# A change to a kernel

A Trainium2 kernel in Tile for eight cores. Each change is traced through the code before it is run; then its result is given, and at the end why.

## The inputs

From the reference program:

~~~python
kernel_name = 'mk_adj_preln_d2_adj_r2_860890'
~~~

The reference program's inputs, by name, type and shape, before any split over the cores:

~~~text
x: bfloat16 [2048, 256]
adj: bfloat16 [2048, 2048]
L0_gnn_W: bfloat16 [256, 256]
L0_gnn_attn_l: bfloat16 [256, 1]
L0_gnn_attn_r: bfloat16 [256, 1]
L1_gnn_W1: bfloat16 [256, 64]
L1_gnn_W2: bfloat16 [64, 64]
L1_gnn_W3: bfloat16 [256, 64]
L1_gnn_U1: bfloat16 [2, 256, 256]
L1_gnn_U2: bfloat16 [2, 256, 256]
L1_gnn_U3: bfloat16 [2, 256, 256]
L1_gnn_gamma: bfloat16 [256]
L1_gnn_beta: bfloat16 [256]
~~~

## The kernel

This version passes the check below.

~~~python
import math
import numpy as np
import concourse.bass as bass
from concourse import mybir
from concourse.masks import make_identity
AF = mybir.ActivationFunctionType
OP = mybir.AluOpType
AX = mybir.AxisListType
ET = mybir.EngineType
bf = mybir.dt.bfloat16
f32 = mybir.dt.float32
N_BIS = 8
RANGE = math.log(20480.0)
W = 258
def input_shard_spec():
    eight = ("core_a", "core_b", "hbm")
    return {"x": (eight, None), "adj": (eight, None)}
def kernel(tc, ins, outs):
    nc = tc.nc
    V, S, G, T = nc.vector, nc.scalar, nc.gpsimd, nc.tensor
    S.preload_act_table_set("natural_log_exp_and_others")
    with (
        tc.sbuf_pool(name="p", bufs=1) as p,
        tc.sbuf_pool(name="w2", bufs=2) as w2,
        tc.psum_pool(name="pb", bufs=1) as pb,
        tc.psum_pool(name="pa", bufs=2) as pa,
    ):
        def mk(shape, dt, name):
            return p.tile(shape, dt, name=name)
        turn = [0]
        def big(shape, dt=f32):
            u = turn[0]
            turn[0] = (u + 1) % 3
            return pb.tile(shape, dt, name="big%d" % u, offset=4096 * u)
        def single(u):
            return [pb.tile([128, 512], f32, name="f%d%d" % (u, k), offset=4096 * u + 2048 * k) for k in range(2)]
        def sm(shape, dt=f32):
            return pa.tile(shape, dt, name="sm")
        as_, aall = mk([128, 4], f32, "as_"), mk([128, 8, 4], f32, "aall")
        hs, hall = mk([128, 2, W], bf, "hs"), mk([128, 8, 2, W], bf, "hall")
        xs, xall = mk([128, 2, W], bf, "xs"), mk([128, 8, 2, W], bf, "xall")
        xas, xaall = mk([128, 2, W], bf, "xas"), mk([128, 8, 2, W], bf, "xaall")
        ks = [mk([64, 256], bf, "ks%d" % s) for s in range(2)]
        kall = [mk([128, 8, 256], bf, "kall%d" % s) for s in range(2)]
        fbs, fball = mk([128, 2, 512], bf, "fbs"), mk([128, 8, 2, 512], bf, "fball")
        css, csall = mk([128, 16], f32, "css"), mk([128, 16], f32, "csall")
        os_, oall = mk([128, 2, 256], bf, "os_"), mk([128, 8, 2, 256], bf, "oall")
        shared = [t[:] for t in (aall, hall, xall, xaall, fball, csall)] + [oall[:, :, 0], oall[:, :, 1]] + [k[0:64] for k in kall]
        with (
            tc.manual_schedule(engines={ET.PE, ET.DVE, ET.Activation, ET.Pool}),
            tc.collective(replica_groups=[list(range(8))], shared_outs=shared, sems=10) as cc,
        ):
            sems = list(cc.sems)
            def gather(dst, src):
                waits.append(send(dst, src))
                wait()
            waits = []
            def wait():
                cc.wait_inc(*waits[0][:2], acquire=[waits[0][2]])
                waits.pop(0)
            def send(dst, src):
                sem = sems.pop(0)
                d = dst.rearrange("p r a b -> p r (a b)") if len(dst.shape) == 4 else dst
                s = src.rearrange("p a b -> p (a b)") if len(src.shape) == 3 else src
                n = cc.remote_dma_broadcast_einops(d, s, remote_sem=sem, repeat="R p f -> S p R f")
                return sem, n, dst
            x = mk([128, 2, 256], bf, "x")
            adj = mk([128, 2, 2048], bf, "adj")
            Ws = mk([128, 2, 256], bf, "Ws")
            alr = mk([128, 2, 2], bf, "alr")
            W1, W3 = mk([128, 2, 64], bf, "W1"), mk([128, 2, 64], bf, "W3")
            Wm2 = mk([64, 64], bf, "Wm2")
            gam, bet = mk([128, 256], bf, "gam"), mk([128, 256], bf, "bet")
            U = [mk([128, 2, 2, 256], bf, "U%d" % k) for k in range(3)]
            ld = nc.sync.dma_start
            ld(out=x[:], in_=ins["x"].rearrange("(t p) d -> p t d", p=128))
            ld(out=Ws[:], in_=ins["L0_gnn_W"].rearrange("(b p) o -> p b o", p=128))
            for k, nm in enumerate(("L0_gnn_attn_l", "L0_gnn_attn_r")):
                ld(out=alr[:, :, k:k + 1], in_=ins[nm].rearrange("(b p) o -> p b o", p=128))
            for t in range(2):
                ld(out=adj[:, t, :], in_=ins["adj"][t * 128:(t + 1) * 128, :])
            ld(out=W1[:], in_=ins["L1_gnn_W1"].rearrange("(b p) o -> p b o", p=128))
            ld(out=Wm2[:], in_=ins["L1_gnn_W2"][:, :])
            ld(out=W3[:], in_=ins["L1_gnn_W3"].rearrange("(b p) o -> p b o", p=128))
            TT = range(2)
            dum = mk([128, 512], bf, "dum")
            V.memset(dum[:], 0.0)
            idf = mk([128, 128], f32, "idf")
            idb = mk([128, 128], bf, "idb")
            idh = mk([128, N_BIS, 128], bf, "idh")
            make_identity(nc, idf[:])
            V.tensor_copy(idb[:], idf[:])
            one = mk([128, 1], bf, "one")
            neg = mk([128, 1], bf, "neg")
            sg = mk([128, 4], bf, "sg")
            kq_ = [mk([128, 4], f32, "kq%d" % k) for k in TT]
            eps = mk([128, 1], f32, "eps")
            mid = mk([128, 1], f32, "mid")
            G.memset(eps[:], 1e-5)
            G.memset(mid[:], -0.5 * RANGE)
            G.memset(one[:], 1.0)
            G.memset(neg[:], -1.0)
            for b in (sg, *kq_, as_):
                G.memset(b[:], 0.0)
            for b in (hs, xs, xas):
                G.memset(b[:, :, 256:258], 1.0)
            qT = [mk([128, 256], bf, "qT%d" % s) for s in range(2)]
            xm1 = mk([128, 2, 256], f32, "xm1")
            G.tensor_scalar(xm1[:], x[:], 1.0, None, OP.subtract)
            G.memset(kall[0][64:128], 0.0)
            G.memset(kall[0][64:65], 1.0)
            for q in qT:
                G.memset(q[64:128], 0.0)
            def warm(k, small=False):
                if k:
                    ps = sm([128, 512]) if small else big([128, 512])
                    for _ in range(k):
                        T.matmul(ps[:], lhsT=dum[:, 0:128], rhs=dum[:], start=True, stop=True)
            fill = []
            post = []
            def slot(k):
                for _ in range(k):
                    if post:
                        post.pop(0)()
                    if fill:
                        fill.pop(0)()
            def flush():
                while fill or post:
                    slot(1)
            WARM = (7, 19, 4, 0, 0, 0, 5, 3)
            warm(WARM[6])
            mv0 = mk([128, 2, 2], f32, "mv0")
            st0 = mk([128, 2, 6], f32, "st0")
            tmp0 = mk([128, 2, 256], f32, "tmp0")
            h0 = mk([128, 2, 256], bf, "h0")
            rs0 = mk([128, 2], f32, "rs0")
            WT = mk([128, 2, 256], bf, "WT")
            Wa = mk([128, 2, 2], bf, "Wa")
            h0T = mk([128, 2, 256], bf, "h0T")
            V.bn_stats(st0[:, 0, :], x[:, 0, :])
            V.bn_stats(st0[:, 1, :], x[:, 1, :])
            V.bn_aggr(mv0[:, 0, :], st0[:, 0, :])
            V.bn_aggr(mv0[:, 1, :], st0[:, 1, :])
            S.activation(rs0[:], mv0[:, :, 1], AF.Ln, bias=eps[:])
            S.activation(rs0[:], rs0[:], AF.Exp, scale=-0.5)
            psw = sm([128, 2, 2, 128], bf)
            for t in range(2):
                for b in range(2):
                    T.transpose(psw[:, b, t, :], Ws[:, t, b * 128:(b + 1) * 128], idb[:])
            warm(WARM[7])
            S.activation(WT[:], psw[:].rearrange("p b t i -> p b (t i)"), AF.Copy)
            for t in range(2):
                V.tensor_scalar(tmp0[:, t, :], x[:, t, :], mv0[:, t, 0:1], 0.0, OP.subtract, OP.max)
            pw = sm([128, 2, 2])
            for b in range(2):
                for o in range(2):
                    T.matmul(pw[:, b, :], lhsT=WT[:, o, b * 128:(b + 1) * 128], rhs=alr[:, o, :], start=o == 0, stop=o == 1)
            S.activation(Wa[:], pw[:], AF.Copy)
            ph0 = sm([128, 2, 2, 128], bf)
            for t in range(2):
                V.tensor_scalar(h0[:, t, :], tmp0[:, t, :], rs0[:, t:t + 1], None, OP.mult)
                for b in range(2):
                    T.transpose(ph0[:, b, t, :], h0[:, t, b * 128:(b + 1) * 128], idb[:])
            V.tensor_copy(h0T[:], ph0[:].rearrange("p b t i -> p b (t i)"))
            pab = big([128, 2, 512])
            pa2 = sm([128, 2])
            ph = big([128, 2, 512])
            for b in range(2):
                T.matmul(pab[:, 1, 0:256], lhsT=Wa[:, b, 1:2].to_broadcast([128, 128]), rhs=h0T[:, b, :], start=b == 0, stop=b == 1)
            for t in range(2):
                for b in range(2):
                    T.matmul(pa2[:, t:t + 1], lhsT=h0T[:, b, t * 128:(t + 1) * 128], rhs=Wa[:, b, 1:2], start=b == 0, stop=b == 1)
            V.tensor_reduce(as_[:, 2:3], pab[:, 1, 0:256], AX.X, OP.max)
            V.tensor_copy(as_[:, 0:2], pa2[:])
            waits.append(send(aall[:], as_[:]))
            for t in range(2):
                for b in range(2):
                    T.matmul(ph[:, t, 0:256], lhsT=h0T[:, b, t * 128:(t + 1) * 128], rhs=Ws[:, b, :], start=b == 0, stop=b == 1)
            V.tensor_copy(hs[:, 0, 0:256], ph[:, 0, 0:256])
            S.activation(hs[:, 1, 0:256], ph[:, 1, 0:256], AF.Copy)
            waits.append(send(hall[:], hs[:]))
            for k in range(3):
                G.dma_start(out=U[k][:], in_=ins["L1_gnn_U%d" % (k + 1)].rearrange("s (b p) o -> p s b o", p=128))
            G.dma_start(out=gam[:], in_=ins["L1_gnn_gamma"][:].partition_broadcast(128))
            G.dma_start(out=bet[:], in_=ins["L1_gnn_beta"][:].partition_broadcast(128))
            wait()
            for b in range(2):
                T.matmul(pab[:, 0, 0:256], lhsT=Wa[:, b, 0:1].to_broadcast([128, 128]), rhs=h0T[:, b, :], start=b == 0, stop=b == 1)
            a1b = mk([128, 256], f32, "a1b")
            S.activation(a1b[:], pab[:, 0, 0:256], AF.Copy)
            adjT = mk([128, 16, 256], bf, "adjT")
            psT = [None, None]
            def adjtr(g, t):
                if t == 0:
                    psT[g] = big([128, 8, 256], bf)
                for k in range(8):
                    j = 8 * g + k
                    T.transpose(psT[g][:, k, t * 128:(t + 1) * 128], adj[:, t, j * 128:(j + 1) * 128], idb[:])
            adjtr(0, 0)
            adjtr(0, 1)
            def adjev(q, eng):
                src = psT[q // 2][:, 4 * (q % 2):4 * (q % 2) + 4, :]
                if eng is V:
                    V.tensor_copy(adjT[:, 4 * q:4 * q + 4, :], src)
                else:
                    S.activation(adjT[:, 4 * q:4 * q + 4, :], src, AF.Copy)
            W1T = mk([64, 2, 128], bf, "W1T")
            W12 = mk([128, 2, 64], bf, "W12")
            psq = sm([64, 2, 128], bf)
            for b in range(2):
                T.transpose(psq[:, b, :], W1[:, b, :], idb[:])
            adjev(0, S)
            S.activation(W1T[:], psq[:], AF.Copy)
            a2x = mk([128, 1], f32, "a2x")
            bj = mk([128, 8, 2], f32, "bj")
            sp = mk([128, 256], f32, "sp")
            rj, F2 = mk([128, 16], f32, "rj"), mk([128, 16], f32, "F2")
            E2 = mk([128, 256], bf, "E2")
            V.tensor_reduce(a2x[:], aall[:, :, 2], AX.X, OP.max)
            V.tensor_scalar(sp[:], a1b[:], a2x[:], 0.0, OP.add, OP.max)
            V.tensor_scalar(bj[:], aall[:, :, 0:2], a2x[:], None, OP.subtract)
            S.activation(E2[:], sp[:], AF.Exp, scale=-0.8)
            bjf = bj[:].rearrange("p a b -> p (a b)")
            S.activation(rj[:], bjf, AF.Exp, scale=0.8)
            S.activation(F2[:], bjf, AF.Exp, scale=0.2)
            t13 = mk([128, 4, 256], bf, "t13")
            for j in (14, 15):
                G.tensor_scalar(t13[:, j - 12, :], E2[:], rj[:, j:j + 1], F2[:, j:j + 1], OP.max, OP.mult)
            wait()
            adjev(1, S)
            adjtr(1, 0)
            adjtr(1, 1)
            warm(WARM[0])
            pwq = sm([128, 2, 64])
            for b in range(2):
                T.matmul(pwq[:, b, :], lhsT=W1T[:, b, :], rhs=Wm2[:], start=True, stop=True)
            pcs = sm([128, 16])
            for j in range(16):
                for t in range(2):
                    T.matmul(pcs[:, j:j + 1], lhsT=adj[:, t, j * 128:(j + 1) * 128], rhs=one[:], start=t == 0, stop=t == 1)
            adjev(2, S)
            adjev(3, S)
            S.activation(W12[:], pwq[:], AF.Copy)
            S.activation(css[:], pcs[:], AF.Copy)
            mu = [mk([128, 16, 2, 66], bf, "mu%d" % t) for t in TT]
            sem = sems.pop(0)
            n = cc.remote_dma_broadcast_einops(csall[:], css[:], remote_sem=sem, rearrange="R p (S f) -> S p (R f)")
            cc.wait_inc(sem, n, acquire=[csall[:]])
            for n in range(N_BIS):
                G.tensor_scalar(idh[:, n, :], idf[:], 2.0 ** -(n + 2), None, OP.mult)
            for b in mu:
                G.memset(b[:, :, :, 64:66], 1.0)
            G.memset(kall[1][64:128], 0.0)
            G.memset(kall[1][64:65], 1.0)
            po = [sm([128, 257]) for t in range(2)]
            t4 = mk([128, 16, 256], bf, "t4")
            t1 = [None] * 4
            def l0a(g):
                if g == 3:
                    t1[g] = t13
                else:
                    t1[g] = w2.tile([128, 4, 256], bf, name="t1")
                for k in range(4 if g < 3 else 2):
                    j = 4 * g + k
                    V.tensor_scalar(t1[g][:, k, :], E2[:], rj[:, j:j + 1], F2[:, j:j + 1], OP.max, OP.mult)
            def l0b(g, a, b):
                V.tensor_tensor(t4[:, 4 * g + a:4 * g + b, :], t1[g][:, a:b, :], adjT[:, 4 * g + a:4 * g + b, :], OP.mult)
            l0a(0)
            for g in range(4):
                if g < 3:
                    l0a(g + 1)
                js = range(4 * g, 4 * g + 4)
                if g < 3:
                    l0b(g, 0, 4)
                    order = [(j, t) for j in js for t in TT]
                else:
                    l0b(g, 0, 2)
                    l0b(g, 2, 4)
                    order = [(j, t) for t in TT for j in js]
                for j, t in order:
                    T.matmul(po[t][:], lhsT=t4[:, j, t * 128:(t + 1) * 128], rhs=hall[:, j // 2, j % 2, 0:257], start=j == 0, stop=j == 15)
            prs = sm([128, 2])
            for t in TT:
                for j in range(16):
                    T.matmul(prs[:, t:t + 1], lhsT=adjT[:, j, t * 128:(t + 1) * 128], rhs=one[:], start=j == 0, stop=j == 15)
            warm(WARM[1])
            x1 = mk([128, 2, 256], f32, "x1")
            rd = mk([128, 2], f32, "rd")
            mv1 = mk([128, 2, 2], f32, "mv1")
            st1 = mk([128, 2, 6], f32, "st1")
            rs1 = mk([128, 2], f32, "rs1")
            xT = mk([128, 2, 256], bf, "xT")
            ez = mk([128, 2, 256], f32, "ez")
            rl = mk([128, 2, 256], f32, "rl")
            for t in TT:
                V.tensor_scalar(rd[:, t:t + 1], po[t][:, 256:257], 1e-9, None, OP.add)
            V.reciprocal(rd[:], rd[:])
            for t in TT:
                S.activation(ez[:, t, :], po[t][:, 0:256], AF.Exp, scale=rd[:, t:t + 1])
            V.scalar_tensor_tensor(rl[:, 1, :], po[1][:, 0:256], rd[:, 1:2], xm1[:, 1, :], OP.mult, OP.add)
            S.activation(rl[:, 0, :], po[0][:, 0:256], AF.Relu, scale=rd[:, 0:1])
            V.scalar_tensor_tensor(ez[:, 0, :], ez[:, 0, :], 1.0, xm1[:, 0, :], OP.min, OP.add)
            V.tensor_tensor(rl[:, 1, :], rl[:, 1, :], xm1[:, 1, :], OP.max)
            V.tensor_tensor(x1[:, 0, :], ez[:, 0, :], rl[:, 0, :], OP.add)
            V.bn_stats(st1[:, 0, :], x1[:, 0, :])
            V.scalar_tensor_tensor(x1[:, 1, :], ez[:, 1, :], 1.0, rl[:, 1, :], OP.min, OP.add)
            V.bn_aggr(mv1[:, 0, :], st1[:, 0, :])
            V.bn_stats(st1[:, 1, :], x1[:, 1, :])
            V.bn_aggr(mv1[:, 1, :], st1[:, 1, :])
            for t in TT:
                S.activation(rs1[:, t:t + 1], mv1[:, t, 1:2], AF.Ln, bias=eps[:])
                S.activation(rs1[:, t:t + 1], rs1[:, t:t + 1], AF.Exp, scale=-0.5)
            for t in TT:
                V.tensor_scalar(ez[:, t, :], x1[:, t, :], mv1[:, t, 0:1], 0.0, OP.subtract, OP.max)
                V.tensor_scalar(xs[:, t, 0:256], ez[:, t, :], rs1[:, t:t + 1], None, OP.mult)
            def xtr(src, dst, t):
                ps = big([128, 2, 128], bf)
                for b in range(2):
                    T.transpose(ps[:, b, :], src[:, t, b * 128:(b + 1) * 128], idb[:])
                if t:
                    V.tensor_copy(dst[:, :, t * 128:(t + 1) * 128], ps[:])
                else:
                    S.activation(dst[:, :, t * 128:(t + 1) * 128], ps[:], AF.Copy)
            def kproj(s, xt, t, pk):
                for b in range(2):
                    T.matmul(pk[:, t, 0:128], lhsT=W3[:, b, :], rhs=xt[:, b, t * 128:(t + 1) * 128], start=b == 0, stop=b == 1)
                if t:
                    V.tensor_copy(ks[s][:, 128:256], pk[:, 1, 0:128])
                else:
                    S.activation(ks[s][:, 0:128], pk[:, 0, 0:128], AF.Copy)
            def qproj(s, xt):
                pq = big([64, 256])
                for b in range(2):
                    T.matmul(pq[:], lhsT=W12[:, b, :], rhs=xt[:, b, :], start=b == 0, stop=b == 1)
                S.activation(qT[s][0:64], pq[:], AF.Copy)
            pk = big([64, 2, 512])
            xtr(xs, xT, 0)
            warm(2, True)
            xtr(xs, xT, 1)
            kproj(0, xT, 0, pk)
            warm(2, True)
            kproj(0, xT, 1, pk)
            qproj(0, xT)
            warm(WARM[2])
            waits.append(send(kall[0][0:64], ks[0][:]))
            waits.append(send(xall[:], xs[:]))
            wait()
            wait()
            rc = mk([128, 2, 2], f32, "rc")
            cs = mk([128, 2], f32, "cs")
            V.tensor_reduce(cs[:], csall[:].rearrange("p (r f) -> p f r", r=8), AX.X, OP.add)
            for t in TT:
                V.tensor_scalar(rc[:, t, 0:1], prs[:, t:t + 1], 1.0, 1e-12, OP.add, OP.max)
                V.tensor_scalar(rc[:, t, 1:2], cs[:, t:t + 1], 1.0, 1e-12, OP.add, OP.max)
            V.reciprocal(rc[:], rc[:])
            x1b = mk([128, 2, 256], f32, "x1b")
            G.tensor_tensor(x1b[:], x1[:], bet[:, None, :].to_broadcast([128, 2, 256]), OP.add)
            eT = mk([128, 2, 16, 128], bf, "eT")
            lg = mk([128, 2, 1024], bf, "lg")
            fm = [mk([128, 16, 128], bf, "mf%d" % t) for t in TT]
            me = [mk([128, 16, 128], bf, "me%d" % t) for t in TT]
            def attend(s, xx, early, finish):
                nm = "a%d" % s
                q = qT[s]
                kf = kall[s][:].rearrange("p r i -> p (r i)")
                nmx = mk([128, 2], bf, nm + "nmx")
                mx = mk([128, 2, 2], f32, nm + "mx")
                nc9 = mk([128, 2], f32, nm + "nc9")
                F = mk([128, 4], f32, nm + "F")
                turn[0] = 0
                def row(t, c):
                    ps = big([128, 1024])
                    for h in range(2):
                        T.matmul(ps[:, h * 512:(h + 1) * 512], lhsT=q[:, t * 128:(t + 1) * 128], rhs=kf[:, c * 1024 + h * 512:c * 1024 + (h + 1) * 512], start=True, stop=True)
                    return ps
                def fold(o, ps):
                    V.tensor_tensor(lg[:, 1, :], lg[:, 0, :], ps[:], OP.max)
                    w = 512
                    while w >= 128:
                        V.tensor_tensor(lg[:, 1, 0:w], lg[:, 1, 0:w], lg[:, 1, w:2 * w], OP.max)
                        w //= 2
                    V.tensor_reduce(o, lg[:, 1, 0:128], AX.X, OP.max, negate=True)
                def ev(c, ps):
                    S.activation(lg[:, c, :], ps[:], AF.Copy)
                def negmax():
                    V.tensor_scalar(nmx[:, 0:1], mx[:, 0, 0:1], mx[:, 0, 1:2], -1.0, OP.max, OP.mult)
                def bcmax(t):
                    ps = sm([128, 128])
                    T.matmul(ps[:], lhsT=nmx[:, t:t + 1].to_broadcast([128, 128]), rhs=idb[:], start=True, stop=True)
                    return ps
                def expT(t, c):
                    ps = big([128, 8, 128])
                    for k in range(8):
                        j = 8 * c + k
                        T.matmul(ps[:, k, :], lhsT=kf[:, j * 128:(j + 1) * 128], rhs=q[:, t * 128:(t + 1) * 128], start=True, stop=True)
                    S.activation(eT[:, t, 8 * c:8 * c + 8, :], ps[:], AF.Exp)
                ps00, ps01, ps10 = row(0, 0), row(0, 1), row(1, 0)
                V.tensor_reduce(mx[:, 0, 0:1], ps00[:], AX.X, OP.max)
                ev(0, ps10)
                ps11 = row(1, 1)
                V.tensor_reduce(mx[:, 0, 1:2], ps01[:], AX.X, OP.max)
                negmax()
                warm(WARM[3 + s], True)
                slot(FILL0[0])
                pn = bcmax(0)
                S.activation(q[64:65, 0:128], pn[64:65, :], AF.Copy)
                expT(0, 0)
                expT(0, 1)
                fold(nmx[:, 1:2], ps11)
                slot(FILL0[1])
                pn = bcmax(1)
                slot(FILL0[2])
                def uni(t, c):
                    V.tensor_scalar(mu[t][:, 8 * c:8 * c + 8, :, 0:64], eT[:, t, 8 * c:8 * c + 8, :].rearrange("p j (h i) -> p j h i", h=2), math.exp(-0.5 * RANGE), None, OP.is_ge)
                def sl(h):
                    return slice(64 * h, 64 * h + 64)
                def fmm(t, h, m, w):
                    for j in range(16):
                        T.matmul(dg[2 * t + h][:, 0:w], lhsT=eT[:, t, j, :], rhs=m[:, j, 0:w], start=j == 0, stop=j == 15)
                def uf(t):
                    for h in TT:
                        fmm(t, h, mu[t][:, :, h, :], 65)
                        if h == 0:
                            S.activation(nc9[:, t:t + 1], dg[2 * t][:, 64:65], AF.Copy, scale=-0.9)
                V.tensor_copy(q[64:65, 128:256], pn[64:65, :])
                uni(0, 0)
                uni(0, 1)
                expT(1, 0)
                expT(1, 1)
                (f0, f1), (k0, k1), (f2, f3) = single(2), single(0), single(1)
                dg = [f0, f1, f2, f3]
                kb = [k0, k1]
                uf(0)
                slot(FILL0[3])
                tbs = [None] * 4
                tbf = [None] * 2
                pend = []
                def upd(i, n):
                    t, h = i // 2, i % 2
                    junk = w2.tile([128, 64], f32, name="junk")
                    V.tensor_tensor_reduce(junk[sl(h)], dg[i][sl(h), 0:64], idf[sl(h), sl(h)], 1.0, 0.0, OP.mult, OP.add, F[sl(h), i:i + 1])
                    ident = idh[:, n - 1, sl(h)]
                    o = kb[h][:, t * 64:t * 64 + 64]
                    if n > 1:
                        lk = kq_[(n - 1) % 2][:, i:i + 1].bitcast(bf)[:, 1:2]
                        T.matmul(o, lhsT=lk.to_broadcast([128, 128]), rhs=idb[:, sl(h)], start=True, stop=False)
                    if n == N_BIS:
                        T.matmul(o, lhsT=neg[:].to_broadcast([128, 128]), rhs=ident, start=False, stop=False)
                    S.activation(sg[sl(h), i:i + 1], F[sl(h), i:i + 1], AF.Sign, bias=nc9[sl(h), t:t + 1])
                    drain()
                    T.matmul(o, lhsT=sg[:, i:i + 1].to_broadcast([128, 128]), rhs=ident, start=n == 1, stop=True)
                    if n < N_BIS:
                        tbs[i] = w2.tile([128, 64], bf, name="tb%d" % i)
                        d = tbs[i][:]
                    else:
                        if h == 0:
                            tbf[t] = w2.tile([128, 128], bf, name="tbf%d" % t)
                        d = tbf[t][:, sl(h)]
                    def tail():
                        S.activation(d, o, AF.Exp, scale=RANGE, bias=mid[:])
                        if n < N_BIS:
                            k = kq_[n % 2]
                            S.activation(k[sl(h), i:i + 1], sg[sl(h), i:i + 1], AF.Identity, scale=2.0 ** -(n + 1), bias=kq_[1 - n % 2][sl(h), i:i + 1] if n > 1 else 0.0)
                    pend.append(tail)
                def drain():
                    while pend:
                        pend.pop(0)()
                def mask(i, n):
                    t, h = i // 2, i % 2
                    m = w2.tile([128, 16, 64], bf, name="m%d" % i)
                    V.tensor_tensor(m[:], eT[:, t, :, sl(h)], tbs[i][:, None, :].to_broadcast([128, 16, 64]), OP.is_ge)
                    fmm(t, h, m, 64)
                uni(1, 0)
                upd(0, 1)
                upd(1, 1)
                drain()
                uni(1, 1)
                uf(1)
                for n in range(2, N_BIS + 1):
                    if s == 0 and n == 7:
                        flush()
                        wait()
                        step2_fills()
                    mask(0, n)
                    if n == 2:
                        upd(2, 1)
                    upd(3, n - 1)
                    slot(FILL(n, 0))
                    mask(1, n)
                    upd(0, n)
                    slot(FILL(n, 1))
                    mask(2, n)
                    upd(1, n)
                    slot(FILL(n, 2))
                    mask(3, n)
                    upd(2, n)
                    slot(FILL(n, 3))
                ap = [None, None]
                def fmask(t, a, b):
                    V.tensor_tensor(fm[t][:, a:b, :], eT[:, t, a:b, :], tbf[t][:, None, :].to_broadcast([128, b - a, 128]), OP.is_ge)
                def fmul(t, a, b):
                    V.tensor_tensor(me[t][:, a:b, :], fm[t][:, a:b, :], eT[:, t, a:b, :], OP.mult)
                    if a == 0:
                        ap[t] = big([128, 257])
                    for j in range(a, b):
                        T.matmul(ap[t][:], lhsT=me[t][:, j, :], rhs=xx[:, j // 2, j % 2, 0:257], start=j == 0, stop=j == 15)
                fmask(0, 0, 8)
                upd(3, N_BIS)
                drain()
                slot(2) if s == 0 else flush()
                fmul(0, 0, 8)
                fmask(0, 8, 16)
                slot(1)
                fmul(0, 8, 16)
                fmask(1, 0, 12)
                slot(1)
                early(ap, 0)
                fmul(1, 0, 8)
                early(ap, 1)
                fmul(1, 8, 12)
                early(ap, 2)
                fmask(1, 12, 16)
                early(ap, 3)
                fmul(1, 12, 16)
                finish(ap)
            ZA = mk([128, 2, 256], f32, "ZA")
            ee = mk([128, 2, 512], f32, "ee")
            xfT = mk([128, 2, 256], bf, "xfT")
            st = {}
            def smooth0(b, j):
                if j == 0:
                    st["ps"] = sm([128, 256])
                ps = st["ps"]
                if j < 16:
                    T.matmul(ps[:], lhsT=xall[:, j // 2, j % 2, b * 128:(b + 1) * 128], rhs=adjT[:, j, :], start=j == 0, stop=False)
                else:
                    T.matmul(ps[:], lhsT=idb[:], rhs=xT[:, b, :], start=False, stop=True)
                    post.append(lambda: S.activation(xfT[:, b, :], ps[:], AF.Copy))
            def uprod(t):
                ps = sm([128, 512])
                for k in TT:
                    for b in TT:
                        T.matmul(ps[:, k * 256:(k + 1) * 256], lhsT=xfT[:, b, t * 128:(t + 1) * 128], rhs=U[k][:, 1, b, :], start=b == 0, stop=b == 1)
                def ev(k):
                    S.activation(fbs[:, t, k * 256:(k + 1) * 256], ps[:, k * 256:(k + 1) * 256], AF.Copy, scale=rc[:, t, k:k + 1])
                    if t and k:
                        waits.append(send(fball[:], fbs[:]))
                for k in TT:
                    post.append(lambda k=k: ev(k))
            def smooth1(t, j):
                if j == 0:
                    st["ps"] = sm([128, 512])
                ps = st["ps"]
                if j < 16:
                    T.matmul(ps[:], lhsT=adjT[:, j, t * 128:(t + 1) * 128], rhs=fball[:, j // 2, j % 2, :], start=j == 0, stop=False)
                elif j < 18:
                    for b in TT:
                        k = j - 16
                        T.matmul(ps[:, k * 256:(k + 1) * 256], lhsT=xfT[:, b, t * 128:(t + 1) * 128], rhs=U[k][:, 0, b, :], start=False, stop=False)
                else:
                    T.matmul(ps[:], lhsT=idb[:], rhs=fbs[:, t, :], start=False, stop=True)
                    def ev(k):
                        c = slice(k * 256, (k + 1) * 256)
                        S.activation(ee[:, t, c], ps[:, c], AF.Copy, scale=rc[:, t, k:k + 1])
                        G.tensor_tensor(ZA[:, t, :], ZA[:, t, :], ee[:, t, c], OP.add)
                    for k in TT:
                        post.append(lambda k=k: ev(k))
            def skip():
                pass
            def z0(t):
                ps = big([128, 256])
                T.matmul(ps[:], lhsT=idb[:], rhs=xs[:, t, 0:256], start=True, stop=False)
                for b in TT:
                    T.matmul(ps[:], lhsT=xaT[:, b, t * 128:(t + 1) * 128], rhs=U[2][:, 0, b, :], start=False, stop=b == 1)
                S.activation(ZA[:, t, :], ps[:], AF.Copy)
            def vstep(t):
                ps = sm([128, 256])
                for b in range(2):
                    T.matmul(ps[:], lhsT=xaT[:, b, t * 128:(t + 1) * 128], rhs=U[2][:, 1, b, :], start=b == 0, stop=b == 1)
                S.activation(xas[:, t, 0:256], ps[:], AF.Copy)
            rr = mk([128, 2], f32, "rr")
            xaT = mk([128, 2, 256], bf, "xaT")
            dgr = mk([128, 2, 128], bf, "dgr")
            def xnorm(ap, t):
                V.reciprocal(rr[:, t:t + 1], ap[t][:, 256:257])
                S.activation(xas[:, t, 0:256], ap[t][:, 0:256], AF.Copy)
                V.tensor_scalar(dgr[:, t, :], idb[:], rr[:, t:t + 1], None, OP.mult)
                ps = big([128, 2, 128])
                for b in range(2):
                    T.matmul(ps[:, b, :], lhsT=xas[:, t, b * 128:(b + 1) * 128], rhs=dgr[:, t, :], start=True, stop=True)
                if t:
                    V.tensor_copy(xaT[:, :, 128:256], ps[:])
                else:
                    S.activation(xaT[:, :, 0:128], ps[:], AF.Copy)
            def early0(ap, k):
                if k == 1:
                    xnorm(ap, 0)
            GAP = (3, 2, 0, 3)
            def finish0(ap):
                pk = big([64, 2, 512])
                kproj(1, xaT, 0, pk)
                slot(GAP[0])
                xnorm(ap, 1)
                slot(GAP[1])
                kproj(1, xaT, 1, pk)
                qproj(1, xaT)
            FILL, FILL0 = lambda n, k: 2 if n < 5 else 1, (3, 3, 3, 4)
            fill.extend(lambda b=b, j=j: smooth0(b, j) for b in TT for j in range(17))
            fill.append(skip)
            fill.extend(lambda t=t: uprod(t) for t in TT)
            fill.append(skip)
            def step2_fills():
                fill.extend(lambda t=t, j=j: smooth1(t, j) for t in TT for j in range(19))
            attend(0, xall, early0, finish0)
            waits.append(send(kall[1][0:64], ks[1][:]))
            for t in TT:
                vstep(t)
            waits.append(send(xaall[:], xas[:]))
            for t in TT:
                z0(t)
            wait()
            wait()
            slot(GAP[3])
            FILL, FILL0 = lambda n, k: 1, (5, 3, 3, 3)
            mv = mk([128, 2, 2], f32, "mv2")
            stt = mk([128, 2, 6], f32, "st2")
            rs = mk([128, 2], f32, "rs2")
            nm2 = mk([128, 1], f32, "nm2")
            def zstat(ap, t, k):
                if k == 0:
                    V.reciprocal(rr[:, t:t + 1], ap[t][:, 256:257])
                if k == 1:
                    V.scalar_tensor_tensor(ZA[:, t, :], ap[t][:, 0:256], rr[:, t:t + 1], ZA[:, t, :], OP.mult, OP.add)
                if k == 2:
                    V.bn_stats(stt[:, t, :], ZA[:, t, :])
                if k == 3:
                    V.bn_aggr(mv[:, t, :], stt[:, t, :])
                    S.activation(rs[:, t:t + 1], mv[:, t, 1:2], AF.Ln, bias=eps[:])
                    S.activation(rs[:, t:t + 1], rs[:, t:t + 1], AF.Exp, scale=-0.5)
            def early1(ap, k):
                zstat(ap, 0, k)
                if k == 3:
                    G.tensor_scalar(nm2[:], mv[:, 0, 0:1], rs[:, 0:1], -1.0, OP.mult, OP.mult)
                    S.activation(ez[:, 0, :], ZA[:, 0, :], AF.Identity, scale=rs[:, 0:1], bias=nm2[:])
                    G.tensor_tensor(ez[:, 0, :], ez[:, 0, :], gam[:], OP.mult)
                    G.tensor_tensor(os_[:, 0, :], ez[:, 0, :], x1b[:, 0, :], OP.add)
                    waits.append(send(oall[:, :, 0], os_[:, 0]))
            def finish1(ap):
                for k in range(4):
                    zstat(ap, 1, k)
                V.scalar_tensor_tensor(ez[:, 1, :], ZA[:, 1, :], mv[:, 1, 0:1], gam[:], OP.subtract, OP.mult)
                V.scalar_tensor_tensor(os_[:, 1, :], ez[:, 1, :], rs[:, 1:2], x1b[:, 1, :], OP.mult, OP.add)
            attend(1, xaall, early1, finish1)
            waits.append(send(oall[:, :, 1], os_[:, 1]))
            wait()
            wait()
        ov = outs[0].rearrange("(r t p) d -> p r t d", p=128, t=2)
        for t, eng in enumerate((nc.sync, nc.scalar)):
            eng.dma_start(out=ov[:, :, t], in_=oall[:, :, t])
~~~

## The check

Each version is built for the chip and then run in the instruction-level simulator with its race detector on. The run must end, and the outputs must be finite and agree with the reference within bounds. A version can fail by a data race, a semaphore race, a deadlock, NaN or inf, wrong values, a read of memory that it has not written, or a refusal by the build. The simulator fills memory that was never written with NaN and refuses most reads of bytes that still belong to an earlier tile. Tile gives a tile its slot at its first write; tiles of one tag take their slots in the order in which the code first writes them, while other ready work may be reordered; a deadlock over slots is found when the kernel is built.

## Change 1, to the kernel above

~~~diff
--- before.py
+++ after.py
@@ -45,10 +45,10 @@
         fbs, fball = mk([128, 2, 512], bf, "fbs"), mk([128, 8, 2, 512], bf, "fball")
         css, csall = mk([128, 16], f32, "css"), mk([128, 16], f32, "csall")
         os_, oall = mk([128, 2, 256], bf, "os_"), mk([128, 8, 2, 256], bf, "oall")
-        shared = [t[:] for t in (aall, hall, xall, xaall, fball, csall)] + [oall[:, :, 0], oall[:, :, 1]] + [k[0:64] for k in kall]
+        shared = [t[:] for t in (aall, hall, xall, xaall, csall)] + [fball[:, :, 0], fball[:, :, 1], oall[:, :, 0], oall[:, :, 1]] + [k[0:64] for k in kall]
         with (
             tc.manual_schedule(engines={ET.PE, ET.DVE, ET.Activation, ET.Pool}),
-            tc.collective(replica_groups=[list(range(8))], shared_outs=shared, sems=10) as cc,
+            tc.collective(replica_groups=[list(range(8))], shared_outs=shared, sems=11) as cc,
         ):
             sems = list(cc.sems)
             def gather(dst, src):
@@ -477,8 +477,9 @@
                 uni(1, 1)
                 uf(1)
                 for n in range(2, N_BIS + 1):
-                    if s == 0 and n == 7:
+                    if s == 0 and n == 6:
                         flush()
+                        wait()
                         wait()
                         step2_fills()
                     mask(0, n)
@@ -543,8 +544,8 @@
                         T.matmul(ps[:, k * 256:(k + 1) * 256], lhsT=xfT[:, b, t * 128:(t + 1) * 128], rhs=U[k][:, 1, b, :], start=b == 0, stop=b == 1)
                 def ev(k):
                     S.activation(fbs[:, t, k * 256:(k + 1) * 256], ps[:, k * 256:(k + 1) * 256], AF.Copy, scale=rc[:, t, k:k + 1])
-                    if t and k:
-                        waits.append(send(fball[:], fbs[:]))
+                    if k:
+                        waits.append(send(fball[:, :, t], fbs[:, t]))
                 for k in TT:
                     post.append(lambda k=k: ev(k))
             def smooth1(t, j):
@@ -552,7 +553,8 @@
                     st["ps"] = sm([128, 512])
                 ps = st["ps"]
                 if j < 16:
-                    T.matmul(ps[:], lhsT=adjT[:, j, t * 128:(t + 1) * 128], rhs=fball[:, j // 2, j % 2, :], start=j == 0, stop=False)
+                    u, r = j // 8, j % 8
+                    T.matmul(ps[:], lhsT=adjT[:, 2 * r + u, t * 128:(t + 1) * 128], rhs=fball[:, r, u, :], start=j == 0, stop=False)
                 elif j < 18:
                     for b in TT:
                         k = j - 16
@@ -562,9 +564,12 @@
                     def ev(k):
                         c = slice(k * 256, (k + 1) * 256)
                         S.activation(ee[:, t, c], ps[:, c], AF.Copy, scale=rc[:, t, k:k + 1])
-                        G.tensor_tensor(ZA[:, t, :], ZA[:, t, :], ee[:, t, c], OP.add)
+                        if k:
+                            G.tensor_tensor(ee[:, t, 0:256], ee[:, t, 0:256], ee[:, t, c], OP.add)
                     for k in TT:
                         post.append(lambda k=k: ev(k))
+            def zadd(t):
+                G.tensor_tensor(ZA[:, t, :], ZA[:, t, :], ee[:, t, 0:256], OP.add)
             def skip():
                 pass
             def z0(t):
@@ -604,13 +609,15 @@
                 slot(GAP[1])
                 kproj(1, xaT, 1, pk)
                 qproj(1, xaT)
-            FILL, FILL0 = lambda n, k: 2 if n < 5 else 1, (3, 3, 3, 4)
+            FILL, FILL0 = lambda n, k: 2 if n < 4 else 1, (5, 4, 4, 8)
             fill.extend(lambda b=b, j=j: smooth0(b, j) for b in TT for j in range(17))
             fill.append(skip)
             fill.extend(lambda t=t: uprod(t) for t in TT)
             fill.append(skip)
             def step2_fills():
                 fill.extend(lambda t=t, j=j: smooth1(t, j) for t in TT for j in range(19))
+                fill.extend([skip, skip])
+                fill.extend(lambda t=t: zadd(t) for t in TT)
             attend(0, xall, early0, finish0)
             waits.append(send(kall[1][0:64], ks[1][:]))
             for t in TT:
@@ -621,7 +628,7 @@
             wait()
             wait()
             slot(GAP[3])
-            FILL, FILL0 = lambda n, k: 1, (5, 3, 3, 3)
+            FILL, FILL0 = lambda n, k: 1, (4, 3, 2, 3)
             mv = mk([128, 2, 2], f32, "mv2")
             stt = mk([128, 2, 6], f32, "st2")
             rs = mk([128, 2], f32, "rs2")
~~~

### Trace

1. Hunks in order.
 - `shared` splits `fball` into `fball[:, :, 0]` and `fball[:, :, 1]`; `sems=10` becomes 11.
 - The receive point in `attend(0)` moves from n==7 to n==6 and gains a second `wait()`.
 - `uprod`'s `ev` sends `fbs[:, t]` into `fball[:, :, t]` for each t.
 - `smooth1` reorders its 16 matmuls by `u, r = j // 8, j % 8`.
 - `smooth1`'s `ev` sums into `ee` on Pool; the new `zadd` adds to `ZA`.
 - Fill rates change in attend 0: `2 if n < 4 else 1` and FILL0 `(5, 4, 4, 8)`.
 - `step2_fills` gains two skips and two `zadd`.
 - Attend 1 FILL0 becomes `(4, 3, 2, 3)`.

2. Semaphore count. Each send pops one: aall, hall, css (popped directly), kall0, xall, fball t=0, fball t=1, kall1, xaall, oall 0, oall 1. That is 11, against 11 supplied. The shared list holds 5 + 4 + 2 = 11 regions. No semaphore is used twice, so no increment can meet another send's wait.

3. Shapes of the new send. `fball[:, :, t]` is [128, 8, 512]; its length is 3, so `d = dst`. `fbs[:, t]` is [128, 512], so `s = src`. The pattern "R p f -> S p R f" then fits with R=8, f=512. The sends such as `send(oall[:, :, 0], os_[:, 0])` have the same rank with f=256. The two regions take bytes 0..1023 and 1024..2047 of each 2048-byte row block, so they are disjoint.

4. Does a send read `fbs` bytes before they are written? `ev(k)` writes columns k*256 onward; the send comes in `if k:`, after k=0 and k=1 of the same t. Later writes for t=1 touch `fbs[:, 1]`, not the bytes the t=0 send is reading. Tile has the access history for both. Closed by `fbs[:, t, k * 256:(k + 1) * 256]`.

5. Attend 0 pops. `fill` holds 34 smooth0, skip, two uprod, skip: 38 entries. FILL0 gives 5+4+4+8 = 21; n=2 reaches 29, n=3 reaches 37, n=4 reaches 41. `smooth0(0,16)` is pop 17, and its evacuation is the post of pop 18, ahead of `smooth0(1,0)` in that pop. `smooth0(1,16)` is pop 34; its evacuation is at pop 35 with skip. `uprod(0)` is pop 36, so all of `xfT` has its writers issued first. Pop 37 runs `ev(0)` of t=0, then `uprod(1)`. Pop 38 runs `ev(1)` of t=0 and sends; pops 39 and 40 finish t=1 and send.

6. Wait queue. Before attend 0 the kall0 and xall entries are both popped, so `waits` is empty. At n==6 `flush()` ensures both fball entries exist, in order t=0, t=1. The two `wait()` calls take exactly those, acquiring both halves. Every core issues both sends before either wait, so no core waits on data whose sender is held behind the same receive. Leaving one entry behind would shift the later pairs; the extra `wait()` prevents that. Later pairs are kall1/xaall and oall 0/1, two waits each.

7. `smooth1` order. j=0 gives u=0,r=0: adjT 0, fball[0,0]. j=7 gives r=7,u=0: adjT 14, fball[7,0]. j=8 gives adjT 1, fball[0,1]. j=15 gives adjT 15, fball[7,1]. Source tile 2r+u pairs with core r, tile u, as in the old `j // 2, j % 2`. All 16 are covered once; `start=j == 0` still falls on the first. Only float summation order changes.

8. Can `zadd` run before `z0` writes `ZA`, to be overwritten or read as unwritten memory? Step-2 fills number 38+2+2 = 42. In attend 0, n=6,7,8 pop 12, then 2+1+1 gives 16. `finish0` pops 3 and 2, giving 21. Then `z0` is issued for both t. `slot(GAP[3])` gives 24. Attend 1 FILL0 4+3+2+3 gives 36; n=2 gives 40, and n=3 pops 41 and 42, the two `zadd`. `z0` is far ahead.

9. Is `ee` complete at `zadd`? `smooth1(0,18)` is pop 19; its `ev(0)` and `ev(1)` are posts of pops 20 and 21. `smooth1(1,18)` is pop 38; its posts run at pops 39 and 40, beside the two skips. `zadd(0)` is pop 41, `zadd(1)` pop 42. Both halves of `ee[:, t]` are written by ScalarE before the Pool add. The Pool operands are all SBUF f32, so the Trainium skill's PSUM page rule that GpSimd cannot touch PSUM is respected. In-place `ee[:, t, 0:256]` has identical input and output ranges. The Pool chain ee then ZA stays in the same partitions, and Tile supplies the semaphores.

10. Does `ZA` get its final value before `zstat`? `flush()` in attend 1 precedes `early(ap, 0)`, and all 42 entries are gone at n=3. ZA + (ee0 + ee1) equals the earlier sum up to rounding.

11. PSUM tag "sm", two slots: is a third ever needed? In attend 0 the open smooth0 tile holds one. `bcmax(0)` takes the other and is read by ScalarE before `expT`. `bcmax(1)` is read by `V.tensor_copy(q[64:65, 128:256], pn[64:65, :])`, issued before `slot(8)`. That slot call covers pops 14 to 21, where pop 18 opens smooth0(1); the evacuation of smooth0(0) precedes it. At pops 36 and 37 two uprod tiles are live, with smooth0(1) already evacuated at pop 35 and no other allocation in the loop.

12. The new overlap is in `finish0`. Pop 20 opens smooth1(1) while smooth1(0) still awaits `ev(1)`; both slots are held. Pop 21 issues that `ev(1)`. Then `vstep(0)` needs a slot: smooth1(0)'s, whose last read is already ahead in ScalarE order. `vstep(1)` needs a slot while smooth1(1) stays open until pop 38. If slots strictly rotated it would ask for smooth1(1)'s and cycle. Slots come from a free pool, and vstep(0)'s tile is released by its own copy into `xas`. The earlier version also held one open smooth1 tile, j=0..16, across both vsteps, which constrains the rotation reading the same way.

13. Attend 1: `bcmax(0)` and `bcmax(1)` share the second slot in turn, each read before the next allocation or before more fills need it. `WARM[4]` is 0, so no small warm tile intervenes. Each smooth group owns a 2 KiB bank, so its `start=True` clears no other group's bits under the Trainium skill's zero-region rule. The `pb` tiles take 12 KiB and `pa` 4 KiB of 16 KiB, as before.

14. Cross-engine cycle check. ScalarE evacuations in the denser slots wait only on matmuls issued earlier; the Pool `ee` add sits ahead of the kall1 send but waits only on ScalarE work issued earlier. At n==6 the receive waits on sends from slots already emitted. No backward dependence appears.

15. Weighing. Counts of semaphores, waits, fills and slots agree, and index pairing is preserved. The riskiest new access is `ZA` in `zadd`, closed by its place after 38 smooth1 entries and two skips, hence after `z0`. The next is the sm slot at `vstep(0)`, closed by the post of pop 21. The forecast is that the version passes; remaining doubt lies in the unseen collective builder.

Verdict before the run: it passes the check (chance of passing: 88 in 100).

### Result

The version passed the check.

## Why change 1 passed

A near version read memory that it had not written, or went out of bounds:

~~~text
concourse.bass_interp.WorkerFailure: Worker process crashed during simulation: 1 (exit code 1), 2 (exit code 1), 3 (exit code 1), 4 (exit code 1), 5 (exit code 1), 8 (exit code 1)
Worker 1 raised RuntimeError: Attempt to read data for sbuf tensor ZA_576 (id: 92) accessed memory that's uninitialized
(The other workers' errors are in this exception's `raised`, and on stderr.)
~~~

From that version to this one:

~~~diff
--- before.py
+++ after.py
@@ -565,7 +565,10 @@
                         c = slice(k * 256, (k + 1) * 256)
                         S.activation(ee[:, t, c], ps[:, c], AF.Copy, scale=rc[:, t, k:k + 1])
-                        G.tensor_tensor(ZA[:, t, :], ZA[:, t, :], ee[:, t, c], OP.add)
+                        if k:
+                            G.tensor_tensor(ee[:, t, 0:256], ee[:, t, 0:256], ee[:, t, c], OP.add)
                     for k in TT:
                         post.append(lambda k=k: ev(k))
+            def zadd(t):
+                G.tensor_tensor(ZA[:, t, :], ZA[:, t, :], ee[:, t, 0:256], OP.add)
             def skip():
                 pass
@@ -614,4 +617,6 @@
             def step2_fills():
                 fill.extend(lambda t=t, j=j: smooth1(t, j) for t in TT for j in range(19))
+                fill.extend([skip, skip])
+                fill.extend(lambda t=t: zadd(t) for t in TT)
             attend(0, xall, early0, finish0)
             waits.append(send(kall[1][0:64], ks[1][:]))
~~~

The easiest place to break was `ZA`. It has no memset: its first writer is `S.activation(ZA[:, t, :], ps[:], AF.Copy)` in `z0`, issued after `attend(0)`.

Starting the step-2 fills at `n == 6` brings the evacuations forward. Attend 0 then makes 12 pops in n=6..8, 2+1+1 in the tail and 3+2 in `finish0`, 21 in all. `smooth1(0, 18)` is pop 19, so its two posts run at pops 20 and 21, before `z0`.

In the near version those posts still held `G.tensor_tensor(ZA[:, t, :], ZA[:, t, :], ee[:, t, c], OP.add)`. Pool read `ZA` with no writer ahead of it, hence "sbuf tensor ZA_576 (id: 92) accessed memory that's uninitialized". The rule is from the check, and the message states it.

Here the posts touch only `ee`: they fill its two halves and sum them. `zadd(t)` touches `ZA`, and as entries 41 and 42 of the list it is issued in attend 1 at n=3, well after `z0`. With the two `skip` entries the `ee` posts of t=1 run at pops 39 and 40, before either `zadd`.

In the original kernel the start at `n == 7` protected the same add: 8+4+5 = 17 pops came before `z0`, and pop 19 fell in `slot(GAP[3])` after it.

On a chip. No chip run of this version is shown, and a pass in the simulator leaves that open.

The trace in hindsight. Steps 8 and 9 decided it: they count `z0` ahead of `zadd` and the `ee` sums ahead of the add, and the recount agrees (21, 24, 36, 40, 42). They did not spell out that the old add at pop 20 would have failed, which the near version shows.

Step 14 is false in "At n==6 the receive waits on sends": `cc.wait_inc` executes nothing by default; later accesses of the acquired `fball` halves wait.

Step 12 rested on an assumed free-pool reading for the `sm` slots; the successful build settles that no slot deadlock arises in this order. The pass also settles the doubt over the collective builder for these 11 regions and semaphores.

To carry over. When queued work with an in-place accumulation is moved earlier, count the pops to find where its deferred post lands, and check that the accumulator's first writer is issued before it.
